# A change to a kernel

A Trainium2 kernel in Tile for eight cores. Each change is traced through the code before it is run; then its result is given, and at the end why.

## The inputs

From the reference program:

~~~python
kernel_name = 'mk_seq_postln_d1_jaxref_r2_4bfdb3'
_drawn_inputs = setup_float32
def setup_float32(seed: int=0):
    np.random.seed(seed)
    _w = jnp.asarray
    def _L0_attn_setup():
        import jax, jax.numpy as jnp
        import numpy as np
        NUM_HEADS = 16
        HIDDEN = 512
        HEAD = HIDDEN // NUM_HEADS
        key = jax.random.key(0)
        k1, k2 = jax.random.split(key)
        embeddings = jax.random.normal(k1, (4, 1024, HIDDEN), dtype=jnp.float32)
        w_qkv = jax.random.normal(k2, (HIDDEN, 3 * HIDDEN), dtype=jnp.float32) * (1.0 / np.sqrt(HIDDEN))
        return {'embeddings': embeddings, 'w_qkv': w_qkv}
    _L0_attn_in = _L0_attn_setup()
    def _L0_ffn_setup():
        import jax, jax.numpy as jnp
        import numpy as np
        BLOCK = 16
        _GRID = jnp.array([0.0, 0.5, 1.0, 1.5, 2.0, 3.0, 4.0, 6.0], dtype=jnp.float32)
        _MID = jnp.array([0.25, 0.75, 1.25, 1.75, 2.5, 3.5, 5.0], dtype=jnp.float32)
        def fp4_quant_dequant(x):
            shape = x.shape
            xb = x.reshape(shape[:-1] + (shape[-1] // BLOCK, BLOCK))
            scale = jnp.max(jnp.abs(xb), axis=-1, keepdims=True) / 6.0
            scale = jnp.maximum(scale, jnp.float32(1e-12))
            xn = xb / scale
            idx = jnp.searchsorted(_MID, jnp.abs(xn))
            q = _GRID[idx] * jnp.sign(xn) * scale
            return q.reshape(shape)
        def fp4_linear(x, w):
            xq = fp4_quant_dequant(x)
            wq = fp4_quant_dequant(w)
            return jnp.einsum('bsk,nk->bsn', xq, wq)
        key = jax.random.key(0)
        k1, k2, k3, k4 = jax.random.split(key, 4)
        H, I = (512, 1408)
        x = jax.random.normal(k1, (4, 2048, H), dtype=jnp.float32)
        w_gate = jax.random.normal(k2, (I, H), dtype=jnp.float32) * 0.02
        w_up = jax.random.normal(k3, (I, H), dtype=jnp.float32) * 0.02
        w_down = jax.random.normal(k4, (H, I), dtype=jnp.float32) * 0.02
        return {'x': x, 'w_gate': w_gate, 'w_up': w_up, 'w_down': w_down}
    _L0_ffn_in = _L0_ffn_setup()
    _d = {'L0_attn_embeddings': _L0_attn_in['embeddings'], 'L0_attn_w_qkv': _L0_attn_in['w_qkv'], 'L0_ffn_w_gate': _L0_ffn_in['w_gate'], 'L0_ffn_w_up': _L0_ffn_in['w_up'], 'L0_ffn_w_down': _L0_ffn_in['w_down']}
    _x0 = _d['L0_attn_embeddings']
    _d['L0_attn_embeddings'] = jax.random.normal(jax.random.fold_in(jax.random.key(0), 1), (8, 1024, 512), dtype=_x0.dtype)
    del _x0
    return _d
def setup_float32(seed=0):
    import zlib
    import numpy as np
    out = dict(_drawn_inputs(seed))
    spreads = {}
    factors = {}
    for name, (base, spread) in spreads.items():
        noise = np.random.default_rng([zlib.crc32(name.encode()), seed]).standard_normal(out[name].shape)
        drawn = base * np.exp(spread * noise) if base else spread * noise
        out[name] = jnp.asarray(drawn.astype(out[name].dtype))
    for name, factor in factors.items():
        out[name] = (out[name] * factor).astype(out[name].dtype)
    return out
def setup_inputs():
    return {k: jnp.asarray(v).astype(jnp.bfloat16) for k, v in setup_float32(0).items()}
~~~

## The kernel

This version passes the check below.

~~~python
import numpy as np
import concourse.tile as tile
from concourse import mybir, masks
BF = mybir.dt.bfloat16
F32 = mybir.dt.float32
I32 = mybir.dt.int32
I16 = mybir.dt.int16
ALU = mybir.AluOpType
ACTF = mybir.ActivationFunctionType
AX = mybir.AxisListType
S, H, NH, D, I = 1024, 512, 16, 32, 1408
NT, KT = S // 128, H // 128
NB_I, NB_H = I // 16, H // 16
R = 8
IS, DS = I // R, H // R
GU = KT * IS
SH = 2 * GU + 11 * DS
CH = (8, 3)
CB = (0, 8)
KSPLIT = ((0, 4, 8, 12, 16), (0, 8, 16))
MAGIC32 = 1.5 * 2.0**22
ATT_SCALE = 1.0 / np.sqrt(np.float32(H)).item()
def input_shard_spec():
    ax = ("core_a", "core_b", "hbm")
    return {
        "L0_attn_embeddings": (ax, None, None),
        "L0_ffn_w_gate": (ax, None),
        "L0_ffn_w_up": (ax, None),
        "L0_ffn_w_down": (ax, None),
    }
def kernel(tc: tile.TileContext, ins: dict, outs: list) -> None:
    nc = tc.nc
    x_d = ins["L0_attn_embeddings"]
    wqkv_d = ins["L0_attn_w_qkv"]
    wg_d, wu_d, wd_d = ins["L0_ffn_w_gate"], ins["L0_ffn_w_up"], ins["L0_ffn_w_down"]
    out_d = outs[0]
    V, A, PE, G = nc.vector, nc.scalar, nc.tensor, nc.gpsimd
    from contextlib import ExitStack
    with ExitStack() as es:
        const = es.enter_context(tc.sbuf_pool(name="const", bufs=1))
        wtmp = es.enter_context(tc.sbuf_pool(name="wtmp", bufs=1))
        ov = es.enter_context(tc.sbuf_pool(name="ov", bufs=1))
        pp = es.enter_context(tc.sbuf_pool(name="pp", bufs=8))
        work = es.enter_context(tc.sbuf_pool(name="work", bufs=2))
        stat = es.enter_context(tc.sbuf_pool(name="stat", bufs=4))
        ps_sc = es.enter_context(tc.psum_pool(name="ps_sc", bufs=2))
        ps_av = es.enter_context(tc.psum_pool(name="ps_av", bufs=1))
        ps_gu = es.enter_context(tc.psum_pool(name="ps_gu", bufs=1))
        ps_m = es.enter_context(tc.psum_pool(name="ps_m", bufs=1))
        ident = const.tile([128, 128], BF, name="ident")
        masks.make_identity(nc, ident[:])
        x_sb = const.tile([128, NT, H], BF, name="x_sb")
        wqkv = const.tile([128, KT, 3 * H], BF, name="wqkv")
        xT = const.tile([128, KT, S], BF, name="xT")
        qT = const.tile([128, 2, 4, S], BF, name="qT")
        qmask = const.tile([128, 2], F32, name="qmask")
        kT = const.tile([128, 4, S], BF, name="kT")
        v_sb = const.tile([128, NT, NH, D + 1], BF, name="v_sb")
        w_mine = const.tile([128, SH], BF, name="w_mine")
        w_gu = const.tile([128, R, 2 * GU], BF, name="w_gu")
        w_dn = const.tile([128, R, 11 * DS], BF, name="w_dn")
        w_raw = wtmp.tile([88, 4, H], BF, name="w_raw")
        wd_raw = wtmp.tile([64, I], BF, name="wd_raw")
        wq_v = wqkv_d[:, :].rearrange("(t p) c -> p t c", p=128)
        xv = x_d[0, :, :].rearrange("(t p) c -> p t c", p=128)
        def load_w(part):
            nc.sync.dma_start(out=wqkv[:, :, part * H:(part + 1) * H], in_=wq_v[:, :, part * H:(part + 1) * H])
        def load_x(t):
            nc.sync.dma_start(out=x_sb[:, t:t + 2, :], in_=xv[:, t:t + 2, :])
        load_x(0)
        load_x(2)
        load_w(1)
        load_x(4)
        load_x(6)
        load_w(0)
        load_w(2)
        nc.sync.dma_start(out=w_raw[:, 0:2, :], in_=wg_d[:, :].rearrange("(a p) c -> p a c", p=88))
        nc.sync.dma_start(out=w_raw[:, 2:4, :], in_=wu_d[:, :].rearrange("(a p) c -> p a c", p=88))
        nc.sync.dma_start(out=wd_raw[:], in_=wd_d[:, :])
        V.memset(v_sb[:, :, :, D:D + 1], 1.0)
        mhalf = const.tile([128, 1], F32, name="mhalf")
        V.memset(mhalf[:], -0.5)
        V.memset(qmask[:], 0.0)
        for w in range(2):
            for a in range(2):
                r0 = 64 * a + 32 * w
                V.memset(qmask[r0:r0 + 32, w:w + 1], 1.0)
        def bc(ap, n):
            return ap.unsqueeze(2).broadcast_to([ap.shape[0], ap.shape[1], n])
        def x_transpose(t):
            pool, tag = ((ps_m, "m"), (ps_gu, "gu0"), (ps_gu, "gu1"), (ps_av, "av"))[t % 4]
            pt = pool.tile([128, KT, 128], BF, name="xtp", tag=tag)
            for k in range(KT):
                PE.transpose(pt[:, k, :], x_sb[:, t, k * 128:(k + 1) * 128], ident[:])
            dst = xT[:, :, t * 128:(t + 1) * 128]
            if t % 2:
                A.copy(dst, pt[:])
            else:
                with tc.high_priority():
                    V.tensor_copy(dst, pt[:])
        gu_n = [0]
        open_units = {}
        def gu_tag():
            gu_n[0] += 1
            tag = "gu%d" % (gu_n[0] % 2)
            if tag in open_units:
                open_units.pop(tag)()
            return tag
        def qk_proj(part, hq, th):
            ps = ps_gu.tile([128, 512], F32, name="qkp", tag=gu_tag())
            c0 = part * H + hq * 128
            ts = slice(th * 512, (th + 1) * 512)
            for k in range(KT):
                PE.matmul(ps[:], lhsT=wqkv[:, k, c0:c0 + 128], rhs=xT[:, k, ts],
                          start=(k == 0), stop=(k == KT - 1))
            if part == 1:
                A.copy(kT[:, hq, ts], ps[:])
            else:
                A.mul(qT[:, 0, hq, ts], ps[:], qmask[:, 0:1])
                A.mul(qT[:, 1, hq, ts], ps[:], qmask[:, 1:2])
        def v_proj(t):
            ps = ps_gu.tile([128, 512], F32, name="vp", tag=gu_tag())
            for k in range(KT):
                PE.matmul(ps[:], lhsT=xT[:, k, t * 128:(t + 1) * 128], rhs=wqkv[:, k, 2 * H:3 * H],
                          start=(k == 0), stop=(k == KT - 1))
            with tc.high_priority():
                V.tensor_copy(v_sb[:, t, :, 0:D], ps[:].rearrange("p (h d) -> p h d", d=D))
        def quant_weights(raw, P, nb, half, tag, bufs):
            am = wtmp.tile([P, nb], F32, name="w_am", tag="w_am" + tag, bufs=bufs)
            sc = wtmp.tile([P, nb], F32, name="w_sc", tag="w_sc" + tag, bufs=bufs)
            inv = wtmp.tile([P, nb], F32, name="w_inv", tag="w_inv" + tag, bufs=bufs)
            off = {"d": (0, 5632), "g": (11264, 15360)}[tag]
            t = ov.tile([P, nb, 16], F32, name="w_t", tag="w_t" + tag, bufs=bufs, offset=off[0])
            a = ov.tile([P, nb, 16], F32, name="w_a", tag="w_a" + tag, bufs=bufs, offset=off[1])
            r3 = raw.rearrange("p (b k) -> p b k", k=16)
            V.tensor_reduce(out=am[:], in_=r3, op=ALU.max, axis=AX.X, apply_absolute_value=True)
            V.tensor_scalar(sc[:], am[:], 1.0 / 6.0, 1e-12, op0=ALU.mult, op1=ALU.max)
            V.reciprocal(inv[:], sc[:])
            V.tensor_scalar(inv[:], inv[:], 1.0 - 2.0**-22, None, op0=ALU.mult)
            if half:
                V.tensor_scalar(sc[:], sc[:], 0.5, None, op0=ALU.mult)
            yield
            V.tensor_tensor(out=t[:], in0=r3, in1=bc(inv[:], 16), op=ALU.mult)
            V.tensor_scalar(a[:].bitcast(I32), t[:].bitcast(I32), 0x7F800000, None, op0=ALU.bitwise_and)
            V.tensor_scalar(a[:], a[:], 1.0, MAGIC32, op0=ALU.max, op1=ALU.mult)
            V.tensor_tensor(out=t[:], in0=t[:], in1=a[:], op=ALU.add)
            G.tensor_tensor(out=t[:], in0=t[:], in1=a[:], op=ALU.subtract)
            return t, sc
        def gather(dst, src):
            with tc.collective(replica_groups=[list(range(8))], shared_outs=[dst[:]], sems=1) as cc:
                (recv,) = cc.sems
                inc = cc.remote_dma_broadcast_einops(dst[:], src, remote_sem=recv, repeat="R p f -> S p R f")
                cc.wait_inc(recv, inc, acquire=[dst[:]])
        def weights():
            pend = []
            def gu_out(m, wq):
                ps = ps_m.tile([128, KT, IS], BF, name="wtp", tag="m")
                for k in range(KT):
                    for a in range(2):
                        PE.transpose(ps[:, k, a * 88:(a + 1) * 88],
                                     wq[:, a, 4 * k:4 * (k + 1), :].rearrange("p k b -> p (k b)"), ident[0:88, 0:88])
                dst = w_mine[:, m * GU:(m + 1) * GU].rearrange("p (t f) -> p t f", t=KT)
                src = ps[:].rearrange("p t (b k) -> p t b k", k=16)
                for c in range(2):
                    n = CH[c]
                    A.copy(dst[:, :, 16 * CB[c]:16 * (CB[c] + n)].rearrange("p t (k b) -> p t b k", b=n),
                           src[:, :, CB[c]:CB[c] + n, :])
            wqs = [wtmp.tile([88, 2, 16, NB_H], BF, name="wgu_q", tag="wgu_q%d" % m) for m in range(2)]
            for j in range(4):
                m, a = j // 2, j % 2
                t, sc = yield from quant_weights(w_raw[:, j, :], 88, NB_H, False, "g", 2)
                G.tensor_tensor(out=wqs[m][:, a, :, :].rearrange("p k b -> p b k"), in0=t[:], in1=bc(sc[:], 16), op=ALU.mult)
                yield
            wq = wtmp.tile([64, I], BF, name="wd_q")
            t, sc = yield from quant_weights(wd_raw[:], 64, NB_I, True, "d", 1)
            gu_out(0, wqs[0])
            t4 = t[:].rearrange("p (r b) k -> p r b k", r=R)
            s4 = sc[:].rearrange("p (r b) -> p r b", r=R)
            yield
            gu_out(1, wqs[1])
            gather(w_gu, w_mine[:, 0:2 * GU])
            yield
            yield
            for c in range(2):
                n = CH[c]
                o = wq[:, 128 * CB[c]:128 * (CB[c] + n)].rearrange("p (k r b) -> p r b k", r=R, b=n)
                for b in range(n):
                    V.tensor_tensor(out=o[:, :, b, :], in0=t4[:, :, CB[c] + b, :],
                                    in1=bc(s4[:, :, CB[c] + b], 16), op=ALU.mult)
            yield
            yield
            ps = ps_m.tile([128, 11, DS], BF, name="wdp", tag="m")
            for j in range(11):
                PE.transpose(ps[:, j, :], wq[:, j * 128:(j + 1) * 128], ident[0:64, 0:64])
            A.copy(w_mine[:, 2 * GU:].rearrange("p (j n) -> p j n", n=DS), ps[:])
            gather(w_dn, w_mine[:, 2 * GU:])
        def scores(t, hp, half):
            hq, w = hp // 2, hp % 2
            sc = ps_sc.tile([128, 2, 512], F32, name="sc", tag="sc")
            for j in range(4):
                kt = half * 4 + j
                for a in range(2):
                    PE.matmul(sc[:, a, j * 128:(j + 1) * 128], lhsT=kT[64 * a:64 * a + 64, hq, kt * 128:(kt + 1) * 128],
                              rhs=qT[64 * a:64 * a + 64, w, hq, t * 128:(t + 1) * 128], start=True, stop=True)
            p = pp.tile([128, 2, 512], BF, name="p", tag="p")
            A.activation(p[:], sc[:], ACTF.Exp, scale=ATT_SCALE)
            return p
        def attn_av(t, hp, ps_pair, av, y):
            for a in range(2):
                h = (hp // 2) * 4 + (hp % 2) + 2 * a
                hl = h % 8
                for kt in range(NT):
                    PE.matmul(av[:, hl, :], lhsT=ps_pair[kt // 4][:, a, (kt % 4) * 128:(kt % 4 + 1) * 128],
                              rhs=v_sb[:, kt, h, :], start=(kt == 0), stop=(kt == NT - 1))
            if hp % 4 == 3:
                g = hp // 4
                rd = stat.tile([128, 8], F32, name="rd", tag="rd")
                cx = work.tile([128, 8, D], BF, name="cx", tag="cx")
                if True:
                    V.reciprocal(rd[:], av[:, :, D])
                    V.tensor_tensor(out=cx[:], in0=av[:, :, 0:D], in1=bc(rd[:], D), op=ALU.mult)
                    V.tensor_tensor(out=y[:, g * 256:(g + 1) * 256], in0=cx[:].rearrange("p h d -> p (h d)"),
                                    in1=x_sb[:, t, g * 256:(g + 1) * 256], op=ALU.add)
        bg = []
        def run_bg(budget):
            while bg and budget > 0:
                cost, fn = bg.pop(0)
                fn()
                budget -= cost
        def need(T, key):
            while key not in T:
                bg.pop(0)[1]()
        def ln_stats(T, key, y, n, fast):
            st = stat.tile([128, 6], F32, name="st", tag="st" + n)
            mv = stat.tile([128, 2], F32, name="mv", tag="mv" + n)
            r = stat.tile([128, 1], F32, name="r", tag="r" + n)
            def fin():
                V.bn_aggr(mv[:], st[:])
                G.tensor_scalar(r[:], mv[:, 1:2], 1e-5, None, op0=ALU.add)
                G.tensor_tensor(out=r[:], in0=r[:], in1=mhalf[:], op=ALU.pow)
                if not fast:
                    G.tensor_scalar(mv[:, 0:1], mv[:, 0:1], -1.0, None, op0=ALU.mult)
                T[key] = (mv, r, fast)
            return [(0.7, lambda: V.bn_stats(st[:], y())), (0.2, fin)]
        def ln_apply(y, outp, mv, r, fast):
            if fast:
                V.tensor_scalar(outp, y, mv[:, 0:1], r[:], op0=ALU.subtract, op1=ALU.mult)
            else:
                G.tensor_scalar(outp, y, mv[:, 0:1], r[:], op0=ALU.add, op1=ALU.mult)
        def quant(T, key, src, nb, mul, tag, fast):
            m1 = work.tile([128, nb], F32, name="m1", tag="m1" + tag)
            sf = work.tile([128, nb], F32, name="sf", tag="sf" + tag)
            ivb = work.tile([128, nb], BF, name="ivb", tag="ivb" + tag)
            scb = work.tile([128, nb], BF, name="scb", tag="scb" + tag)
            t = work.tile([128, 16, nb], BF, name="qt", tag="qt" + tag)
            e = work.tile([128, 16, nb], BF, name="qe", tag="qe" + tag)
            q = work.tile([128, 16, nb], BF, name="qq", tag="qq" + tag)
            kb = lambda ap: ap.unsqueeze(1).broadcast_to([128, 16, nb])
            eng = V if fast else G
            us = nb * 16 / 960.0
            def scales():
                V.tensor_scalar(sf[:], m1[:], 1.0 / 6.0, 1e-12 * mul, op0=ALU.mult, op1=ALU.max)
                with nc.allow_low_precision(reason="scale rounded to bf16 as the data it multiplies"):
                    V.reciprocal(ivb[:], sf[:])
                G.tensor_copy(scb[:], sf[:])
            def last():
                V.tensor_tensor(out=t[:], in0=t[:], in1=e[:], op=ALU.add)
                eng.tensor_tensor(out=t[:], in0=t[:], in1=e[:], op=ALU.subtract)
                eng.tensor_tensor(out=q[:], in0=t[:], in1=kb(scb[:]), op=ALU.mult)
                T[key] = q[:].rearrange("p k b -> p (k b)")
            h = nb if nb <= 32 else nb // 2
            res = [(h * 16 / 960.0, lambda b0=b0: V.tensor_reduce(out=m1[:, b0:b0 + h],
                    in_=src()[:, :, b0:b0 + h].rearrange("p k b -> p b k"), op=ALU.max, axis=AX.X,
                    apply_absolute_value=True)) for b0 in range(0, nb, h)]
            return res + [
                (0.25 + nb / 110.0, scales),
                (us * (1.0 if tag == "x" else 0.5) + 0.1, lambda: V.tensor_tensor(out=t[:], in0=src(), in1=kb(ivb[:]), op=ALU.mult)),
                (us * 0.25 + 0.1, lambda: V.tensor_scalar(e[:].bitcast(I16), t[:].bitcast(I16), 0x7F80, None, op0=ALU.bitwise_and)),
                (us * 0.25 + 0.1, lambda: V.tensor_scalar(e[:], e[:], 1.0, 96.0, op0=ALU.max, op1=ALU.mult)),
                (us * 0.5 + 0.1, last)]
        def ffn(t, y):
            last = t == NT - 1
            T = {}
            ev = []
            def at(step):
                return lambda fn: ev.append((step, len(ev), fn))
            def fast():
                return last or t >= 6 or state["drain"]
            def push(items):
                bg.extend(items)
                if fast():
                    run_bg(1e9)
            @at(1)
            def _():
                push(ln_stats(T, "ln1", lambda: y[:], "a", fast()))
            @at(3)
            def _():
                need(T, "ln1")
                T["x1"] = work.tile([128, H], BF, name="x1", tag="x1", bufs=4)
                ln_apply(y[:], T["x1"][:], *T["ln1"])
            @at(5)
            def _():
                push(quant(T, "xq", lambda: T["x1"][:].rearrange("p (b k) -> p k b", k=16), NB_H, 1.0, "x", fast()))
            u0 = U0[t]
            @at(u0 - 2)
            def _():
                need(T, "xq")
                pt = ps_gu.tile([128, KT, 128], BF, name="xqp", tag=gu_tag())
                T["xqT"] = work.tile([128, KT, 128], BF, name="xqT", tag="xqT")
                for k in range(KT):
                    PE.transpose(pt[:, k, :], T["xq"][:, k * 128:(k + 1) * 128], ident[:])
                V.tensor_copy(T["xqT"][:], pt[:])
                T["hT"] = work.tile([128, 11, 128], BF, name="hT", tag="hT")
                T["h"] = [work.tile([128, 16, R * n], BF, name="h", tag="h%d" % n) for n in CH]
            def tanh_gate(u):
                c, k0, k1, ps, N = u
                th = work.tile([128, 256], F32, name="th", tag="th")
                sg = work.tile([128, 256], BF, name="sg", tag="sg")
                up = work.tile([128, 256], BF, name="up", tag="up")
                A.activation(th[:, 0:N], ps[:, 0, 0:N], ACTF.Tanh, scale=0.5)
                A.copy(up[:, 0:N], ps[:, 1, 0:N])
                return th, sg, up
            def gate_up(u, th, sg, up):
                c, k0, k1, ps, N = u
                with tc.high_priority():
                    V.scalar_tensor_tensor(out=sg[:, 0:N], in0=th[:, 0:N], scalar=1.0, in1=ps[:, 0, 0:N], op0=ALU.add, op1=ALU.mult)
                (V if fast() else G).tensor_tensor(out=T["h"][c][:, k0:k1, :].rearrange("p k b -> p (k b)"), in0=sg[:, 0:N],
                                                   in1=up[:, 0:N], op=ALU.mult)
            def closer(tag, u, *tiles):
                done = []
                def close():
                    if not done:
                        done.append(1)
                        if open_units.get(tag) is close:
                            del open_units[tag]
                        gate_up(u, *tiles)
                open_units[tag] = close
                return close
            def unit(i, c, k0, k1):
                n = CH[c]
                N = (k1 - k0) * R * n
                def mm(m):
                    for k in range(KT):
                        off = m * GU + k * IS + 16 * CB[c] + k0 * n
                        PE.matmul(T["ps"][:, m, 0:N].rearrange("p (k r b) -> p k r b", k=k1 - k0, r=R), lhsT=T["xqT"][:, k, :],
                                  rhs=w_gu[:, :, off:off + (k1 - k0) * n].rearrange("p r (k b) -> p k r b", b=n),
                                  start=(k == 0), stop=(k == KT - 1))
                def gate():
                    T["tag"] = gu_tag()
                    T["ps"] = ps_gu.tile([128, 2, 256], F32, name="gu", tag=T["tag"])
                    mm(0)
                def up():
                    mm(1)
                    u = (c, k0, k1, T["ps"], N)
                    T["fin%d" % i] = closer(T["tag"], u, *tanh_gate(u))
                if last or t >= 6:
                    at(u0 + 2 * i)(lambda: (gate(), up()))
                else:
                    at(u0 + 2 * i)(gate)
                    at(u0 + 2 * i + 1)(up)
                at(u0 + 2 * i + 2)(lambda: T["fin%d" % i]())
            units = [(c, k0, k1) for c in range(2) for k0, k1 in zip(KSPLIT[c], KSPLIT[c][1:])]
            def quant_h(c, d):
                at(u0 + d)(lambda: push(quant(T, "hq%d" % c, lambda: T["h"][c][:], R * CH[c], 2.0, "h%d" % c, fast())))
            def transpose_h(c, d):
                @at(u0 + d)
                def _():
                    need(T, "hq%d" % c)
                    n = CH[c]
                    pt2 = ps_gu.tile([128, 8, 128], BF, name="hp", tag=gu_tag())
                    for j in range(n):
                        PE.transpose(pt2[:, j, :], T["hq%d" % c][:, j * 128:(j + 1) * 128], ident[:])
                    A.copy(T["hT"][:, CB[c]:CB[c] + n, :], pt2[:, 0:n, :])
            for i, u in enumerate(units):
                unit(i, *u)
            quant_h(0, 9)
            quant_h(1, 13)
            transpose_h(0, 17)
            transpose_h(1, 19)
            tp = u0 + (28 if t < 4 else 21)
            def down(j0, j1):
                if j0 == 0:
                    T["pd"] = ps_m.tile([128, R, DS], F32, name="pd", tag="m")
                for j in range(j0, j1):
                    PE.matmul(T["pd"][:], lhsT=T["hT"][:, j, :], rhs=w_dn[:, :, j * DS:(j + 1) * DS],
                              start=(j == 0), stop=(j == 10))
            for i, (j0, j1) in enumerate(((0, 3), (3, 6), (6, 9), (9, 11))):
                at(tp + i)(lambda j0=j0, j1=j1: down(j0, j1))
            @at(tp + 4)
            def _():
                T["z"] = work.tile([128, H], BF, name="z", tag="z")
                push([(0.6, lambda: V.tensor_tensor(out=T["z"][:], in0=T["pd"][:].rearrange("p r n -> p (r n)"),
                                                    in1=T["x1"][:], op=ALU.add))]
                     + ln_stats(T, "ln2", lambda: T["z"][:], "b", fast()))
            @at(tp + 7)
            def _():
                need(T, "ln2")
                o = work.tile([128, H], BF, name="o", tag="o")
                ln_apply(T["z"][:], o[:], *T["ln2"])
                every = ov.tile([128, R, H], BF, name="every", tag="every", bufs=2, offset=0)
                gather(every, o[:])
                nc.sync.dma_start(out=out_d[:, t * 128:(t + 1) * 128, :].rearrange("r p c -> p r c"), in_=every[:])
            ev.sort(key=lambda x: x[:2])
            now = 0
            while ev:
                if state["drain"]:
                    now = max(now, ev[0][0])
                while ev and ev[0][0] <= now:
                    ev.pop(0)[2]()
                yield
                now += 1
        U0 = (18, 17, 17, 17, 17, 16, 12, 8)
        E = mybir.EngineType
        es.enter_context(tc.manual_schedule(engines={E.PE, E.Activation, E.DVE}))
        for t in range(4):
            x_transpose(t)
        qk_proj(1, 0, 0)
        for t in range(4, 8):
            x_transpose(t)
        qk_proj(0, 0, 0)
        qk_proj(1, 0, 1)
        gens = [weights()]
        state = {"drain": False}
        pending = []
        jobs = []
        for qd in range(1, 4):
            jobs += [(qk_proj, 1, qd, 0), (qk_proj, 1, qd, 1), (qk_proj, 0, qd, 0)]
        vj = [(v_proj, t) for t in range(NT)]
        jobs = jobs[0:3] + vj[0:5] + vj[5:8] + jobs[3:6] + jobs[6:9] + [(qk_proj, 0, qd, 1) for qd in range(4)]
        def flush(lag):
            while len(pending) > lag:
                t, hp, pair = pending.pop(0)
                if hp == 0:
                    state["y"] = work.tile([128, H], BF, name="y", tag="y")
                if hp % 4 == 0:
                    state["av"] = ps_av.tile([128, 8, D + 1], F32, name="av", tag="av")
                attn_av(t, hp, pair, state["av"], state["y"])
                if hp == 7:
                    gens.append(ffn(t, state["y"]))
        def filler(s, ab):
            def job():
                if jobs:
                    j = jobs.pop(0)
                    j[0](*j[1:])
            job()
            if ab:
                flush(3 if s < 6 else 2 if s == 6 else 1)
            for g in list(gens):
                if next(g, "end") == "end":
                    gens.remove(g)
            job()
            run_bg(0.8)
        for s in range(8 * NT):
            t, hp = s // 8, s % 8
            pair = []
            for half in range(2):
                pair.append(scores(t, hp, half))
                filler(s, half) if half == 0 else None
            pending.append((t, hp, pair))
            filler(s, 1)
        flush(0)
        state["drain"] = True
        while gens:
            for g in gens[::-1]:
                if next(g, "end") == "end":
                    gens.remove(g)
~~~

## The check

Each version is built for the chip and then run in the instruction-level simulator with its race detector on. The run must end, and the outputs must be finite and agree with the reference within bounds. A version can fail by a data race, a semaphore race, a deadlock, NaN or inf, wrong values, a read of memory that it has not written, or a refusal by the build. The simulator fills memory that was never written with NaN and refuses most reads of bytes that still belong to an earlier tile. Tile gives a tile its slot at its first write; tiles of one tag take their slots in the order in which the code first writes them, while other ready work may be reordered; a deadlock over slots is found when the kernel is built.

## Change 1, to the kernel above

~~~diff
--- before.py
+++ after.py
@@ -1,4 +1,5 @@
 import numpy as np
+import concourse.bass as bass
 import concourse.tile as tile
 from concourse import mybir, masks
 BF = mybir.dt.bfloat16
@@ -20,6 +21,8 @@
 KSPLIT = ((0, 4, 8, 12, 16), (0, 8, 16))
 MAGIC32 = 1.5 * 2.0**22
 ATT_SCALE = 1.0 / np.sqrt(np.float32(H)).item()
+GUARD_SLOT = 10
+SCORE_LIMIT = 60.0
 def input_shard_spec():
     ax = ("core_a", "core_b", "hbm")
     return {
@@ -290,15 +293,16 @@
                 bg.extend(items)
                 if fast():
                     run_bg(1e9)
-            @at(1)
+            d0 = 2 if t == 0 else 0
+            @at(1 + d0)
             def _():
                 push(ln_stats(T, "ln1", lambda: y[:], "a", fast()))
-            @at(3)
+            @at(3 + d0)
             def _():
                 need(T, "ln1")
                 T["x1"] = work.tile([128, H], BF, name="x1", tag="x1", bufs=4)
                 ln_apply(y[:], T["x1"][:], *T["ln1"])
-            @at(5)
+            @at(5 + d0)
             def _():
                 push(quant(T, "xq", lambda: T["x1"][:].rearrange("p (b k) -> p k b", k=16), NB_H, 1.0, "x", fast()))
             u0 = U0[t]
@@ -409,6 +413,72 @@
                     ev.pop(0)[2]()
                 yield
                 now += 1
+        mk = const.tile([128, 4], F32, name="mk")
+        mq = const.tile([128, 8], F32, name="mq")
+        head_sel = const.tile([128, 4], F32, name="head_sel")
+        flag = const.tile([1, 1], I32, name="flag")
+        V.memset(head_sel[:], 0.0)
+        for g in range(4):
+            V.memset(head_sel[32 * g:32 * g + 32, g:g + 1], 1.0)
+        bgs = []
+        def abs_max(out, in_):
+            return lambda: V.tensor_reduce(out=out, in_=in_, op=ALU.max, axis=AX.X, apply_absolute_value=True)
+        def range_stats(part, qd):
+            if part == 1:
+                bgs.append(abs_max(mk[:, qd:qd + 1], kT[:, qd, :]))
+            else:
+                for w in range(2):
+                    bgs.append(abs_max(mq[:, 2 * qd + w:2 * qd + w + 1], qT[:, w, qd, :]))
+        def guard_flag():
+            while bgs:
+                bgs.pop(0)()
+            m2 = stat.tile([128, 2], F32, name="m2", tag="m2")
+            V.tensor_reduce(out=m2[:, 0:1], in_=mk[:], op=ALU.max, axis=AX.X)
+            V.tensor_reduce(out=m2[:, 1:2], in_=mq[:], op=ALU.max, axis=AX.X)
+            pr = stat.tile([128, 1], F32, name="pr", tag="pr")
+            V.tensor_tensor(out=pr[:], in0=m2[:, 0:1], in1=m2[:, 1:2], op=ALU.mult)
+            ps = ps_m.tile([1, 4], F32, name="gb", tag="m")
+            PE.matmul(ps[:], lhsT=pr[:], rhs=head_sel[:], start=True, stop=True)
+            mb = stat.tile([1, 1], F32, name="mb", tag="mb")
+            V.tensor_reduce(out=mb[:], in_=ps[:], op=ALU.max, axis=AX.X)
+            V.tensor_scalar(flag[:], mb[:], SCORE_LIMIT / ATT_SCALE, None, op0=ALU.is_gt)
+        def exact_attention(y0, av, pairs):
+            qs = ov.tile([128, 2, 4, 128], BF, name="qs", offset=0)
+            p = ov.tile([128, 2, 512], BF, name="xp", offset=2048)
+            pT = ov.tile([128, NT, 128], BF, name="xpT", offset=4096)
+            mx = stat.tile([128, 1], F32, name="mx", tag="mx", bufs=1)
+            rd = stat.tile([128, 1], F32, name="rx", tag="rx", bufs=1)
+            cx = stat.tile([128, D], F32, name="cxx", tag="cxx", bufs=1)
+            sc = ps_sc.tile([128, 2, 512], F32, name="sc", tag="sc")
+            pt = ps_gu.tile([128, NT, 128], BF, name="ptp", tag="gu0")
+            o = ps_gu.tile([128, D + 1], F32, name="ox", tag="gu1")
+            with tc.For_i(0, NT, 1) as i:
+                V.tensor_copy(qs[:], qT[:, :, :, bass.ds(i * 128, 128)])
+                for h in range(NH):
+                    hq, w, a = h // 4, h % 2, (h % 4) // 2
+                    rows = slice(64 * a, 64 * a + 64)
+                    for half in range(2):
+                        PE.matmul(sc[:, half, :], lhsT=qs[rows, w, hq, :], rhs=kT[rows, hq, half * 512:(half + 1) * 512],
+                                  start=True, stop=True)
+                    V.tensor_reduce(out=mx[:], in_=sc[:], op=ALU.max, axis=AX.XY)
+                    V.tensor_scalar(mx[:], mx[:], -ATT_SCALE, None, op0=ALU.mult)
+                    A.activation(p[:], sc[:], ACTF.Exp, bias=mx[:], scale=ATT_SCALE)
+                    for kt in range(NT):
+                        PE.transpose(pt[:, kt, :], p[:, kt // 4, (kt % 4) * 128:(kt % 4 + 1) * 128], ident[:])
+                    V.tensor_copy(pT[:], pt[:])
+                    for kt in range(NT):
+                        PE.matmul(o[:], lhsT=pT[:, kt, :], rhs=v_sb[:, kt, h, :], start=(kt == 0), stop=(kt == NT - 1))
+                    V.reciprocal(rd[:], o[:, D:D + 1])
+                    V.tensor_scalar(cx[:], o[:, 0:D], rd[:], None, op0=ALU.mult)
+                    xs = x_sb[:, bass.ds(i, 1), h * D:(h + 1) * D]
+                    V.tensor_tensor(out=xs, in0=xs, in1=cx[:].unsqueeze(1), op=ALU.add)
+            V.tensor_copy(y0[:], x_sb[:, 0, :])
+            V.memset(qT[:], 0.0)
+            V.memset(v_sb[:, :, :, 0:D], 0.0)
+            V.memset(av[:, :, 0:D], 0.0)
+            V.memset(av[:, :, D:D + 1], 1.0)
+            for p in pairs:
+                V.memset(p[:], 1.0)
         U0 = (18, 17, 17, 17, 17, 16, 12, 8)
         E = mybir.EngineType
         es.enter_context(tc.manual_schedule(engines={E.PE, E.Activation, E.DVE}))
@@ -419,6 +489,7 @@
             x_transpose(t)
         qk_proj(0, 0, 0)
         qk_proj(1, 0, 1)
+        range_stats(1, 0)
         gens = [weights()]
         state = {"drain": False}
         pending = []
@@ -432,6 +503,7 @@
                 t, hp, pair = pending.pop(0)
                 if hp == 0:
                     state["y"] = work.tile([128, H], BF, name="y", tag="y")
+                state["y%d" % t] = state["y"]
                 if hp % 4 == 0:
                     state["av"] = ps_av.tile([128, 8, D + 1], F32, name="av", tag="av")
                 attn_av(t, hp, pair, state["av"], state["y"])
@@ -442,6 +514,8 @@
                 if jobs:
                     j = jobs.pop(0)
                     j[0](*j[1:])
+                    if j[0] is qk_proj and j[3] == 1:
+                        range_stats(j[1], j[2])
             job()
             if ab:
                 flush(3 if s < 6 else 2 if s == 6 else 1)
@@ -450,7 +524,15 @@
                     gens.remove(g)
             job()
             run_bg(0.8)
+            if bgs:
+                bgs.pop(0)()
         for s in range(8 * NT):
+            if s == GUARD_SLOT - 2:
+                guard_flag()
+            if s == GUARD_SLOT:
+                bad = nc.values_load(flag[0:1, 0:1], min_val=0, max_val=1)
+                with tc.If(bad > 0):
+                    exact_attention(state["y0"], state["av"], [p for _, _, pair in pending for p in pair])
             t, hp = s // 8, s % 8
             pair = []
             for half in range(2):
~~~

### Trace

1. Hunks in order.
 - Import of `bass`; constants `GUARD_SLOT = 10` and `SCORE_LIMIT = 60.0`.
 - `ffn`: for t = 0 the steps 1, 3, 5 become 3, 5, 7.
 - New const tiles `mk`, `mq`, `head_sel`, `flag`; functions `range_stats`, `guard_flag` (PSUM tag "m", stat tags m2, pr, mb) and `exact_attention` (`ov` offsets 0, 2048, 4096; tags sc, gu0, gu1; a `For_i`).
 - `range_stats(1, 0)` after the first projections; the name `state["y%d"]`; range statistics after jobs with th = 1; one `bgs` item per filler.
 - In the main loop: `guard_flag()` at s = 8; `values_load` and `tc.If` at s = 10.

2. Are all columns of `mk` and `mq` written before `guard_flag` reads them? The job list holds 3 + 8 + 3 + 3 + 4 = 21 entries. Each s calls `filler` twice and each filler calls `job()` twice, so s = 0 to 4 takes 20 jobs and s = 5 takes the last. `if j[0] is qk_proj and j[3] == 1` short-circuits for `(v_proj, t)`, whose tuple has no index 3. Entries (1, qd, 1) with qd 1..3 give `mk` columns 1..3; the explicit `range_stats(1, 0)` gives column 0. Entries (0, qd, 1) with qd 0..3 give all eight `mq` columns. Both halves of kT or qT exist by then, since each th = 0 projection comes earlier in the code. Items left over are emitted by `while bgs: bgs.pop(0)()`.

3. Operands of the guard. `abs_max` reads bf16 SBUF and writes one F32 column. `pr` is [128,1] and `head_sel` [128,4], both F32, so the matmul gives [1,4] in one bank. All 128 `head_sel` rows are cleared, then rows 32g.. are set in column g. DVE reduces `ps` from PSUM into `mb`, and `is_gt` writes the int32 `flag`. One PSUM input per instruction, as the Trainium skill requires of VectorE.

4. Is PSUM tag "m" (one slot) free at s = 8? `weights()` yields twice per j (8), once in quant "d" (9), after gu_out(0) (10), after the gather (11), 12, after the scaling (13), 14; call 15 does `wdp` and ends. Two calls per s put call 15 in the first filler of s = 7, with its `A.copy` in the same step. The first `pd` comes at ffn step 46 and beyond. No holder stays open across s = 8, so `gb` takes the slot in order.

5. Which way does the branch go? q and k entries have variance near 1: embeddings are standard normal and `w_qkv` is scaled by 1/sqrt(512). Per-partition maxima over four heads and 1024 tokens are about 4. The product is about 16, and 32 rows sum to about 500 to 550. The limit is 60 / 0.0442 = 1357. `flag` is 0, so the body is built but not executed, and `Exp` without max subtraction stays as before.

6. The names used at s = 10. At s = 8, second filler, `flush(1)` flushes (0,7); its ffn generator is appended and steps with now = 0 in that same filler. At s = 9 it makes now 1 and 2, and (1,0) is flushed, so `state["y"]` is the t = 1 tile and `state["av"]` its first group. `state["y0"]` was stored while t was 0, so the key exists. `pending` holds only (1,1) with two `p` tiles. Could y0 have been read already when the branch replaces it? The `ln1` statistics now run at step 3, in the first filler of s = 10, after the If. With the old step 1 they would have run at s = 9; `d0 = 2` closes that.

7. Does the delay harm anything later? x1 at step 5 and xq pushed at 7 both precede step u0 − 2 = 16. `y` has two slots; t = 2 first writes its y at its hp = 3, around s = 20, while y0 is last read at step 5, s = 11. No cycle arises.

8. Slots in the branch. At s = 10 `open_units` is empty, because the first unit comes at step 18, so taking gu0 and gu1 without `gu_tag()` leaves no open gate/up tile blocking. The two `sc` tiles of s = 9 have been read by their Exps, and the branch takes one. `pt` is 8·128·2 = 2048 bytes, one bank; `o` is 132 bytes. `av` already holds heads 0 and 2 and is written by memset only; its later matmuls use start on each head.

9. `ov` overlap: qs 0–2048, xp 2048–4096, xpT 4096–6144 lie over the "d" tiles at 0 and 5632. The last read of that `t` is in call 13, s = 6, which precedes these writes in the code. `every` is first written later, at tp + 7. Offset overlaps of this kind already exist between "every" and w_t/w_a, and the new accesses stand wholly between their lifetimes.

10. Operands in the body. `qs[rows, w, hq, :]` and `kT[rows, hq, ...]` both start at partition 0 or 64. `AX.XY` over [128,2,512] gives [128,1]. The transposes write bf16 into a bf16 PSUM tile. `xs` is [128,1,32], matching `cx[:].unsqueeze(1)`. The `ds` offsets are free-dimension only. DVE writes to PSUM (`av` memsets) are F32. No GpSimd instruction touches PSUM.

11. Space, bytes per partition: const about 100,032; wtmp 15,648; ov 19,456; pp 16,384; work 54,656; stat 896; in all about 207,072. Additions: four const tiles at 32 (128), m2, pr and mb with four buffers (384), mx and rx (64), cxx (128), that is 704. The total of 207,776 is below about 212,800.

12. Control flow. `values_load` reads `flag`, a DVE write that Tile orders. The If is one unit in which outside instructions do not interleave, and the loop's back-edge barrier sits inside it. Can a core wait in it for another? Both weight gathers stand before s = 8 in the code and the output gathers much later; the body has no collective, and every core issues the same sequence. How the builder combines `manual_schedule`, a nested `For_i` and outstanding gathers is not shown in these lines; nothing printed forms a cycle.

13. Weighing. Values are unchanged, since the branch is not taken and the t = 0 delay only moves work. The riskiest new access is y0's overwrite inside the If against the `ln1` read; `d0 = 2` places that read after it. The remaining risk is builder support for the branch with its inner loop. The forecast is a pass.

Verdict before the run: it passes the check (chance of passing: 75 in 100).

### Result

The version passed the check.

## Why change 1 passed

A near version deadlocked:

~~~text
concourse.bass_interp.DeadlockException: Deadlock detected!
Tile p_939 (needed by I-919, BassTileLoopBlock from kernel.py::446) is waiting for a slot of tag 'p' (without tag= or offset=, a tile's tag is its name) of pool 'pp' (bufs=8); only 2 of that tag's slots are held (by p_873, p_884), but this control-flow block can't start until as many are free as its body uses.
If the tiles on a line above must be live at the same time, raise bufs= for their tag or give some of them another tag.
Core 0 deadlocked waiting for tile slot p_939 (space=SB, bytes=262144, tag=Some("p_pp_104")) in instruction I-919
[cut]
~~~

From that version to this one:

~~~diff
--- before.py
+++ after.py
@@ -444,29 +444,29 @@
             V.tensor_scalar(flag[:], mb[:], SCORE_LIMIT / ATT_SCALE, None, op0=ALU.is_gt)
         def exact_attention(y0, av, pairs):
+            qs = ov.tile([128, 2, 4, 128], BF, name="qs", offset=0)
+            p = ov.tile([128, 2, 512], BF, name="xp", offset=2048)
+            pT = ov.tile([128, NT, 128], BF, name="xpT", offset=4096)
+            mx = stat.tile([128, 1], F32, name="mx", tag="mx", bufs=1)
+            rd = stat.tile([128, 1], F32, name="rx", tag="rx", bufs=1)
+            cx = stat.tile([128, D], F32, name="cxx", tag="cxx", bufs=1)
+            sc = ps_sc.tile([128, 2, 512], F32, name="sc", tag="sc")
+            pt = ps_gu.tile([128, NT, 128], BF, name="ptp", tag="gu0")
+            o = ps_gu.tile([128, D + 1], F32, name="ox", tag="gu1")
             with tc.For_i(0, NT, 1) as i:
-                qs = work.tile([128, 2, 4, 128], BF, name="qs", tag="h8")
                 V.tensor_copy(qs[:], qT[:, :, :, bass.ds(i * 128, 128)])
                 for h in range(NH):
                     hq, w, a = h // 4, h % 2, (h % 4) // 2
                     rows = slice(64 * a, 64 * a + 64)
-                    sc = ps_sc.tile([128, 2, 512], F32, name="sc", tag="sc")
                     for half in range(2):
                         PE.matmul(sc[:, half, :], lhsT=qs[rows, w, hq, :], rhs=kT[rows, hq, half * 512:(half + 1) * 512],
                                   start=True, stop=True)
-                    mx = stat.tile([128, 1], F32, name="mx", tag="mx")
                     V.tensor_reduce(out=mx[:], in_=sc[:], op=ALU.max, axis=AX.XY)
                     V.tensor_scalar(mx[:], mx[:], -ATT_SCALE, None, op0=ALU.mult)
-                    p = pp.tile([128, 2, 512], BF, name="p", tag="p")
                     A.activation(p[:], sc[:], ACTF.Exp, bias=mx[:], scale=ATT_SCALE)
-                    pt = ps_gu.tile([128, NT, 128], BF, name="ptp", tag="gu0")
                     for kt in range(NT):
                         PE.transpose(pt[:, kt, :], p[:, kt // 4, (kt % 4) * 128:(kt % 4 + 1) * 128], ident[:])
-                    pT = pp.tile([128, NT, 128], BF, name="pT", tag="p")
                     V.tensor_copy(pT[:], pt[:])
-                    o = ps_gu.tile([128, D + 1], F32, name="ox", tag="gu1")
                     for kt in range(NT):
                         PE.matmul(o[:], lhsT=pT[:, kt, :], rhs=v_sb[:, kt, h, :], start=(kt == 0), stop=(kt == NT - 1))
-                    rd = stat.tile([128, 1], F32, name="rx", tag="rx")
-                    cx = stat.tile([128, D], F32, name="cxx", tag="cxx")
                     V.reciprocal(rd[:], o[:, D:D + 1])
                     V.tensor_scalar(cx[:], o[:, 0:D], rd[:], None, op0=ALU.mult)
~~~

The easiest place to break is slot supply for the block. The message states the rule: a control-flow block "can't start until as many are free as its body uses". At s = 10 `pending` still holds (1,1), whose two `p` tiles are read by `attn_av` only after the block and are passed in as `pairs`; they are likely `p_873` and `p_884`.

The near version made scratch inside the loop from the same pool: `p = pp.tile([128, 2, 512], BF, name="p", tag="p")` and `pT = pp.tile(..., tag="p")`, 32 tiles over 16 heads. Six of the eight slots were free. The block waited for more, while the two holders are released only by reads that follow it.

This version draws none of its scratch from `pp`: `p = ov.tile([128, 2, 512], BF, name="xp", offset=2048)` and `pT = ov.tile(..., offset=4096)`, made once before `tc.For_i`. The body's remaining shared tags need one slot each. `sc` has two slots and s = 9's scores are already consumed by `A.activation`; gu0 and gu1 have no open unit before ffn step 18. In `ov`, the "d" tiles are last read in call 13 of `weights()`, at s = 6. Hence the block can start.

On a chip. No chip run of this version is shown, and a pass in the simulator leaves that open.

The trace in hindsight. Steps 8 and 9 decided it: they match the PSUM and `ov` scratch tiles to free slots or dead bytes; `mx`, `rx` and `cxx`, on tags of their own, are only counted in step 11. Neither says that a block needs all its slots before it starts, nor that keeping scratch out of `pp` matters beside the pending pair; step 6 names that pair but draws no slot conclusion. Step 13 instead called the y0 overwrite riskiest. The byte total 207,776, the 21 jobs and call 15 at s = 7 recount correctly. Step 12 left open how the builder treats the block with `manual_schedule`; the pass settles that it builds here. Step 5's estimate keeps the branch untaken, so the values `exact_attention` would produce were likely not run.

To carry over. When a change adds an If or loop whose body takes tiles from a shared tag while tiles that the body does not use hold slots of that tag across the block, count those slots, and check that the body's full need fits in the rest before the block starts.
